# A change to a kernel

A Trainium2 kernel in raw Bass. Each change is traced through the code before it is run; then its result is given, and at the end why.

## The inputs

From the reference program:

~~~python
kernel_name = 'mk_gnn_preln_d4_gnn_r8_1c03f0'
~~~

The reference program's inputs, by name, type and shape:

~~~text
x: float32 [12500, 64]
src: int32 [200000]
dst: int32 [200000]
edge_attr_32: float32 [200000, 32]
edge_type_16: int32 [200000]
L0_gnn_weight: float32 [16, 64, 64]
L0_gnn_h_bias: float32 [64]
L0_gnn_loop_weight: float32 [64, 64]
L1_gnn_W: float32 [64, 128]
L1_gnn_b: float32 [64]
L2_gnn_W1: float32 [160, 128]
L2_gnn_b1: float32 [128]
L2_gnn_W2: float32 [128, 64]
L2_gnn_b2: float32 [64]
L2_gnn_Wn: float32 [64, 64]
L2_gnn_bn: float32 [64]
L3_gnn_u: float32 [256, 64]
L3_gnn_W1: float32 [96, 128]
L3_gnn_b1: float32 [128]
L3_gnn_W2: float32 [192, 64]
L3_gnn_b2: float32 [64]
~~~

## The kernel

This version passes the check below. Parts that the changes do not touch are left out, as marked.

~~~python
from contextlib import ExitStack
import concourse.bass as bass
from concourse import mybir
F32 = mybir.dt.float32
BF16 = mybir.dt.bfloat16
I32 = mybir.dt.int32
ALU = mybir.AluOpType
ACT = mybir.ActivationFunctionType
AX = mybir.AxisListType
DVE_ENGINE = mybir.EngineType.DVE
SP_ENGINE = mybir.EngineType.SP
ACT_ENGINE = mybir.EngineType.Activation
PE_ENGINE = mybir.EngineType.PE
P = 128
D = 64
FE = 32
# ... lines 17 to 19 left out
N = 12500
E = 200000
KW = 7
BLK = P * KW
NB = -(-N // BLK)
NPAD = NB * BLK
ACC_W = NPAD + P
PAIRS = NB // 2
TILES = 4
GE = P * TILES
PER = 8
SLOTS = 4
ITERS = -(-E // (GE * PER))
G = ITERS * PER
CH = -(-G // P)
PAD_DST = -1000000.0
MAX_PASSES = -(-N // P)
EPS = 1e-5
assert NB % 2 == 0 and GE == 512
def gnn_program(nc, x, src, dst, edge_attr, edge_type, w_rel, b_rel, w_loop, w_sum, b_sum,
                w1_mlp, b1_mlp, w2_mlp, b2_mlp, wn_mlp, bn_mlp, w1_lin, b1_lin, w2_lin, b2_lin, out):
    rel_table = nc.dram_tensor("rel_table", [NPAD * RELS, D], F32).ap()
    h1_table = nc.dram_tensor("h1_table", [NPAD, D], F32).ap()
    snd_table = nc.dram_tensor("snd_table", [NPAD, H], F32).ap()
    rcv_table = nc.dram_tensor("rcv_table", [ACC_W, H], F32).ap()
    h3_table = nc.dram_tensor("h3_table", [NPAD, D], F32).ap()
    with ExitStack() as ctx:
        def sb(name, shape, dt=F32, scope=ctx):
            return scope.enter_context(nc.sbuf_tensor(name, shape, dt))
        held = []
        def sem(name):
            held.append(nc.alloc_semaphore(name=name))
            return held[-1]
        def end_phase():
            nc.clear_and_free_semaphores(held)
            held.clear()
# ... lines 56 to 62 stand in the diff
        schedule = sb("schedule", [1, NB + 1], I32)
        passes = sb("passes", [1, 1], I32)
        share = sb("share", [P, NB, KW])
        iota = sb("iota", [P, P])
        window_iota = sb("window_iota", [P, P])
        ident = sb("ident", [P, P])
        ident_bf = sb("ident_bf", [P, P], BF16)
        wc1 = sb("wc1", [D + 1, D])
        wc2 = sb("wc2", [DEG + 1, D + 2 * H])
# ... lines 72 to 77 left out
        w_edge = sb("w_edge", [P, TILES * H])
# ... lines 79 to 93 left out
def setup(nc, sem, env):
# ... lines 95 to 99 left out
    w_edge, acc, base_row, passes = env["w_edge"], env["acc"], env["base_row"], env["passes"]
    zeroed = sem("setup_zeroed")
    const_ready = sem("setup_const_ready")
    loaded = sem("setup_loaded")
# ... lines 104 to 110 left out
    with ExitStack() as scope:
        def sb(name, shape, dt=F32):
            return scope.enter_context(nc.sbuf_tensor(name, shape, dt))
        raw_dst = sb("raw_dst", [P, CH, GE], I32)
        raw_src = sb("raw_src", [P, CH, GE], I32)
        raw_typ = sb("raw_typ", [P, CH, GE], I32)
        dst_f = sb("dst_f", [P, CH, GE])
        src_f = sb("src_f", [P, CH, GE])
        row_f = sb("row_f", [P, CH, GE])
        off_f = sb("off_f", [P, CH, GE])
        real = sb("real", [P, CH, GE])
        bad = sb("bad", [P, CH, GE])
        first = sb("first", [P, CH])
        base_f = sb("base_f", [P, CH])
# ... lines 125 to 130 left out
        base_wide = sb("base_wide", [P, CH, NB])
        block_end = sb("block_end", [P, 1])
        iteration = sb("iteration", [NB, G])
        touched = sb("touched", [NB, G])
        ready = sb("ready", [NB, 1])
        turn_ps = [scope.enter_context(nc.psum_tensor(f"turn_ps{i}", [P, 512], F32)) for i in range(4)]
        row_ps = scope.enter_context(nc.psum_tensor("row_ps", [P, 512], F32))
# ... lines 138 to 142 left out
        full_blocks = N // BLK
        tail_parts = (N - full_blocks * BLK) // KW
        tail_nodes = N - full_blocks * BLK - tail_parts * KW
        lists = [(env["rel_dst"], off_f), (env["idx_src"], src_f), (env["idx_rel"], row_f)]
        with nc.Block() as block:
            @block.gpsimd
            def _(pool):
                nc.gpsimd.memset(raw_dst[:, CH - 1, :], int(PAD_DST)).then_inc(zeroed, 1)
                nc.gpsimd.memset(raw_src[:, CH - 1, :], 0).then_inc(zeroed, 1)
                nc.gpsimd.memset(raw_typ[:, CH - 1, :], 0).then_inc(zeroed, 1)
# ... lines 153 to 162 left out
                nc.gpsimd.iota(iteration[:, :].rearrange("b (i g) -> b i g", g=PER), [[1, ITERS], [0, PER]],
# ... lines 164 to 167 left out
            def _(sp):
                loads = []
                sp.wait_ge(zeroed, 7)
                for raw, edges in ((raw_dst, dst), (raw_src, src), (raw_typ, edge_type)):
                    loads.append((raw[:, 0:CH - 1, :],
                                  edges[0:full_rows].rearrange("(c g e) -> g c e", g=P, e=GE)))
                    loads.append((raw[0:tail_rows, CH - 1, :],
                                  edges[full_rows:full_rows + tail_rows * GE].rearrange("(g e) -> g e", e=GE)))
                    loads.append((raw[tail_rows:tail_rows + 1, CH - 1, 0:tail_edges],
                                  edges[E - tail_edges:E].rearrange("(a e) -> a e", a=1)))
# ... lines 178 to 182 left out
                loads.append((xs[tail_parts:tail_parts + 1, full_blocks, 0:tail_nodes * D],
                              x[N - tail_nodes:N, :].rearrange("(a k) f -> a (k f)", a=1)))
                bias = lambda b: b.rearrange("(a f) -> a f", a=1)
# ... lines 186 to 190 left out
                loads.append((wp0[D:D + 1, 0:D], bias(env["b_rel"])))
                loads.append((w_sum_raw[:, :], env["w_sum"]))
                loads.append((wc1[D:D + 1, :], bias(env["b_sum"])))
# ... lines 194 to 196 left out
                loads.append((wc2[D:D + 1, 0:D], bias(env["bn_mlp"])))
                loads.append((wc2[D:D + 1, D + H:], bias(env["b1_mlp"])))
                for u in range(TILES):
                    loads.append((w_edge[FE * u:FE * u + FE, H * u:H * u + H], env["w1_mlp"][2 * D:, :]))
                loads.append((wp2[:, :], env["w2_mlp"]))
                loads.append((wc2[DEG:DEG + 1, 0:D], bias(env["b2_mlp"])))
                loads.append((wc3[0:D, :], env["w2_lin"][0:D, :]))
                loads.append((wc3[D:D + 1, :], bias(env["b2_lin"])))
                loads.append((wp3a[0:D + FE, :], env["w1_lin"]))
                loads.append((wp3a[D + FE:D + FE + 1, :], bias(env["b1_lin"])))
                loads.append((wp3b[:, :], env["w2_lin"][D:, :]))
                for to, of in loads:
                    sp.dma_start(to, of).then_inc(loaded, 16)
                sp.wait_ge(loaded, 16 * len(loads))
                sp.sem_inc(loaded, 1)
            n_loads = 9 + 3 + 12 + TILES + 7
            all_loaded = 16 * n_loads + 1
            @block.vector
            def _(dve):
                done = [0]
                def link(ins):
                    done[0] += 1
                    ins.then_inc(chain, 1)
                    dve.wait_ge(chain, done[0])
# ... lines 221 to 223 left out
                dve.wait_ge(loaded, all_loaded)
# ... lines 225 to 227 left out
                link(nc.vector.scalar_tensor_tensor(out=row_f[:, :, :], in0=src_f[:, :, :],
                                                    scalar=float(RELS), in1=row_f[:, :, :],
                                                    op0=ALU.mult, op1=ALU.add))
                link(nc.vector.tensor_scalar(base_f[:, :], dst_f[:, :, 0], 0.0, float(N - 1), ALU.is_lt,
# ... lines 232 to 234 left out
                def spread(t):
                    return t[:, :].unsqueeze(2).to_broadcast([P, CH, GE])
# ... lines 237 to 240 left out
                link(nc.vector.scalar_tensor_tensor(out=bad[:, :, :], in0=off_f[:, :, :], scalar=float(P),
# ... lines 242 to 245 left out
                nc.vector.tensor_scalar(passes[:, :], fast[0:1, :], float(1 - MAX_PASSES), float(MAX_PASSES),
                                        ALU.mult, ALU.add)
                link(nc.vector.tensor_scalar(base_f[:, :], first[:, :], fast[:, 0:1], None, ALU.mult))
                link(nc.vector.tensor_copy(base_wide[:, :, :],
                                           base_f[:, :].unsqueeze(2).to_broadcast([P, CH, NB])))
                nc.vector.tensor_tensor(off_f[:, :, :], dst_f[:, :, :], spread(base_f),
                                        ALU.subtract).then_inc(lists_ready, 1)
                link(nc.vector.tensor_copy(w0_parts[:, 0, :], w0[:, :]))
                link(nc.vector.tensor_tensor(w0[:, :], w0[:, :], w0_parts[:, 0, :], ALU.subtract))
                link(nc.vector.tensor_copy(w0_parts[:, 1, :], w0[:, :]))
                nc.vector.tensor_tensor(w0_parts[0:D, 2, :], w0[0:D, :], w0_parts[0:D, 1, :], ALU.subtract)
# ... lines 257 to 263 stand in the diff
                nc.vector.tensor_reduce(ready[:, :], touched[:, :], AX.X, ALU.max).then_inc(ready_made, 1)
                dve.wait_ge(turned, len(lists) * CH + 3)
                nc.vector.tensor_copy(wc1[0:D, :], w_ps[0:D, 0:D])
                nc.vector.tensor_copy(wp1[0:D, 0:D], w_ps[0:D, D:2 * D])
                nc.vector.memset(wp1[DEG:DEG + 1, D:D + 1], 1.0)
                nc.vector.memset(schedule[:, 0:1], 0)
                dve.wait_ge(turned, len(lists) * CH + 4)
                nc.vector.tensor_copy(schedule[:, 1:NB + 1], sum_ps[0:1, 64:64 + NB])
            @block.tensor
            def _(pe):
# ... lines 274 to 277 left out
                for a, (_, laid) in enumerate(lists):
                    for c in range(CH):
                        n = a * CH + c
                        if n >= 4:
                            pe.wait_ge(evacuated, n - 3)
                        view = laid[:, c, :].rearrange("g (p u) -> g u p", u=TILES)
                        for u in range(TILES):
# ... lines 285 to 287 left out
                for c in range(CH):
                    last = nc.tensor.matmul(row_ps[0:NB, c * P:(c + 1) * P], base_wide[:, c, :], ident[:, :],
# ... lines 290 to 294 left out
                                        ident[0:D, 0:D]).then_inc(turned, 1)
                pe.wait_ge(ready_made, 1)
                nc.tensor.matmul(sum_ps[0:1, 64:64 + NB], ready[:, :], ident[0:NB, 0:NB], start=True,
                                 stop=True).then_inc(turned, 1)
            @block.scalar
            def _(act):
                for n in range(len(lists) * CH):
                    to, c = lists[n // CH][0], n % CH
# ... lines 303 to 312 stand in the diff
def first_nodes(nc, sem, xs, w0_parts, table, ident):
    step = sem("first_step")
    var_ready = sem("first_var_ready")
    std_ready = sem("first_std_ready")
    h_ready = sem("first_h_ready")
    turn_begun = sem("first_turn_begun")
    turned = sem("first_turned")
    high_ready = sem("first_high_ready")
# ... lines 321 to 329 left out
    with ExitStack() as scope:
        def sb(n, shape, dt=F32):
            return scope.enter_context(nc.sbuf_tensor("first_" + n, shape, dt))
        def ps(n, shape):
            return scope.enter_context(nc.psum_tensor("first_" + n, shape, F32))
# ... lines 335 to 345 left out
        row_ps = [ps(f"row_ps{i}", [P, 1024]) for i in range(2)]
        with nc.Block() as block:
            @block.tensor
            def _(pe):
                pe.sem_inc(turned, 2)
                pe.sem_inc(own_ready, 1)
                pe.sem_inc(rows_ready, 2 * KW)
                with pe.Fori(0, PAIRS) as q:
                    for s in range(2):
# ... lines 355 to 357 left out
                        pe.sem_inc(turn_begun, 1)
# ... lines 359 to 365 left out
                        def project(to, k, c0, c1):
                            nodes = slice(k * P, (k + 1) * P)
                            nc.tensor.matmul(to, ht_ab[s][:, nodes], w0_parts[:, 0, c0:c1], start=True,
                                             stop=False)
                            nc.tensor.matmul(to, ht_ab[s][:, nodes], w0_parts[:, 1, c0:c1], start=False,
                                             stop=False)
                            return nc.tensor.matmul(to, ht_ac[s][:, nodes], w0_parts[:, 2, c0:c1],
# ... lines 373 to 376 left out
                        for k in range(KW):
                            slot = (s * KW + k) % 2
                            pe.wait_ge(rows_copied, b * KW + k + 1)
                            for c in range(0, RELS * D, 512):
                                last = project(row_ps[slot][:, c:c + 512], k, D + c, D + c + 512)
                            last.then_inc(rows_ready, 1)
            @block.scalar
            def _(act):
                act.sem_inc(rows_copied, 2)
# ... lines 386 to 389 left out
                with act.Fori(0, PAIRS) as q:
                    for s in range(2):
# ... lines 392 to 394 left out
                        nc.scalar.copy(ht_ab[s][0:D, :], ht_ps[0:D, 0:BLK]).then_inc(high_ready, 1)
                        for k in range(KW):
# ... lines 397 to 399 left out
                            nc.scalar.copy(rows[slot][:, :], row_ps[slot][:, :]).then_inc(rows_copied, 1)
# ... lines 401 to 403 left out
            def _(pool):
                with pool.Fori(0, PAIRS) as q:
                    for s in range(2):
# ... lines 407 to 409 left out
                        pool.sem_inc(copy_begun, 1)
                        nc.gpsimd.tensor_copy(ht_ac[s][0:D, :], ht_ab[s][0:D, :]).then_inc(high_copied, 1)
            @block.vector
            def _(dve):
                dve.sem_inc(own_added, 1)
                dve.sem_inc(low_ready, 1)
                def linker(b, at):
                    done = [at]
                    def link(ins):
                        done[0] += 1
                        ins.then_inc(step, 1)
                        dve.wait_ge(step, b * STEPS + done[0])
                    return link
                def normalise(q, s):
# ... lines 424 to 427 left out
                    dve.sem_inc(var_ready, 1)
# ... lines 429 to 434 left out
                    dve.sem_inc(h_ready, 1)
                def split(q, s):
# ... lines 437 to 445 left out
                    dve.sem_inc(low_ready, 1)
# ... lines 447 to 462 left out
                dve.sem_inc(var_ready, 1)
                add_own(NB - 1)
            @block.sync
            def _(sp):
                to = table.rearrange("(b p k r) f -> b k p (r f)", p=P, k=KW, r=RELS)
                for s in range(2):
                    sp.sem_inc(stored[s], 16)
                with sp.Fori(0, PAIRS) as q:
                    for s in range(2):
                        b = q * 2 + s
                        for k in range(KW):
                            slot = (s * KW + k) % 2
                            sp.wait_ge(rows_copied, b * KW + k + 3)
                            sp.dma_start(to[bass.ds(b, 1), k].rearrange("a p f -> (a p) f"),
                                         rows[slot][:, :]).then_inc(stored[slot], 16)
                for s in range(2):
                    sp.wait_ge(stored[s], 16 * KW * PAIRS + 16)
# ... lines 480 to 486 left out
def layer_phase(nc, sem, layer, env):
    name = f"layer{layer}_"
    mlp = layer == 2
    final = layer == 3
    nxt = layer + 1
    acc = env["hidden_acc"] if mlp else env["acc"]
# ... lines 493 to 497 left out
    xs, rel_dst, edge_attr, out = env["xs"], env["rel_dst"], env["edge_attr"], env["out"]
    width = H if mlp else D
    sums = D + FE + 1 if layer == 0 else width
    idx_in = [sem(name + f"idx_in{g}") for g in range(PER)]
    gather_begun = sem(name + "gather_begun")
    branch_begun = sem(name + "branch_begun")
# ... lines 504 to 509 left out
    if layer in (0, 2):
        attr_in = [sem(name + f"attr_in{g}") for g in range(PER)]
    if layer == 0:
        attr_ready = sem(name + "attr_ready")
    if mlp:
        rcv_in = [sem(name + f"rcv_in{g}") for g in range(PER)]
# ... lines 516 to 520 left out
    SLOT_PER, SLOT, DONE = 1, 1 + PER - SLOTS, 1 + PER
# ... lines 522 to 541 left out
    with ExitStack() as scope:
        def sb(n, shape, dt=F32):
            return scope.enter_context(nc.sbuf_tensor(name + n, shape, dt))
        def ps(n, shape=(P, 512), dt=F32):
            return scope.enter_context(nc.psum_tensor(name + n, list(shape), dt))
        idx_slot = [sb(f"idx{g}", [P, TILES], I32) for g in range(PER)]
        msg = [sb(f"msg{g}", [P, TILES, P if layer == 0 else width]) for g in range(PER)]
        sel = [sb(f"sel{j}", [P, TILES, P]) for j in range(SLOTS)]
        attr = [sb(f"attr{j}", [P, TILES * FE]) for j in range(SLOTS)] if layer in (0, 2) else None
        sum_ps = [ps(f"sum_ps{i}") for i in range(2)]
        if mlp:
            sel_bf = [sb(f"sel_bf{j}", [P, TILES, P], BF16) for j in range(SLOTS)]
            sel_t = [sb(f"sel_t{i}", [P, TILES * P]) for i in range(2)]
            attr_t = [sb(f"attr_t{i}", [P, P]) for i in range(2)]
            rcv = [sb(f"rcv{j}", [P, H]) for j in range(SLOTS)]
            flip_ps = ps("flip_ps")
            sel_ps = flip_ps[:, 0:TILES * P // 2].bitcast(BF16)
            attr_ps = flip_ps[:, TILES * P // 2:TILES * P // 2 + P]
# ... lines 560 to 570 left out
        rows = sb("rows", [P, 2, KW * H]) if nxt == 2 else None
        zero_rows = sb("zero_rows", [P, H]) if nxt == 2 else None
        post_ps = ps("post_ps")
        own_ps = ps("own_ps") if not final else None
        ht_ps = ps("ht_ps") if not final else None
        row_ps = [ps(f"row_ps{i}") for i in range(2)] if nxt == 2 else None
        lin_ps = ps("lin_ps", (P, 1024)) if final else None
        out_w = D + 1 if nxt == 2 else D
        stores = 2 if nxt == 2 else 1
# ... lines 580 to 601 stand in the diff
                    with eng.If(lo < hi):
                        with eng.Fori(lo, hi) as i:
                            edges(p, nc.s_assert_within(
                                i, min_val=0, max_val=ITERS - 1,
                                skip_runtime_bounds_check_because="the schedule ends at ITERS"))
                    with eng.If(p == n_passes - 1):
                        nodes(b)
                if each_pass:
                    each_pass(p)
        with nc.Block() as block:
            @block.gpsimd
            def _(pool):
                of = table[0] if mlp else table
                with pool.Fori(0, load_passes(pool)) as p:
                    with pool.Fori(0, ITERS) as i:
                        n = p * ITERS + i
                        for g in range(PER):
                            pool.wait_ge(idx_in[g], n * 16 + 16)
                            pool.wait_ge(summed, n * PER + g + SLOT_PER)
                            pool.sem_inc(gather_begun, 1)
                            for u in range(TILES):
# ... lines 623 to 627 left out
            def _(sp):
                full = E // GE
                tail_parts = (E - full * GE) // TILES
                groups = edge_attr[0:full * GE, :].rearrange("(g p u) f -> g p (u f)", p=P, u=TILES)
                def load_idx(i, g):
                    sp.dma_start(idx_slot[g][:, :],
                                 idx[:, bass.ds((i * PER + g) * TILES, TILES)]).then_inc(idx_in[g], 16)
                def load_attr(n, i, g, base):
                    j = g % SLOTS
                    sp.wait_ge(flipped if mlp else attr_ready, n * PER + g + 1)
                    if (ITERS - 1) * PER + g < full:
                        at = nc.s_assert_within(i * PER + g, min_val=0, max_val=full - 1,
                                                skip_runtime_bounds_check_because="i is below ITERS")
                        sp.dma_start(attr[j][:, :],
                                     groups[bass.ds(at, 1)].rearrange("a p f -> (a p) f")
                                     ).then_inc(attr_in[g], 16)
                    else:
                        sp.sem_inc(branch_begun, 1)
                        with sp.If(i < ITERS - 1):
                            safe = nc.s_assert_within(
                                i * PER + g, min_val=0, max_val=full - 1,
                                skip_runtime_bounds_check_because="i is below the last iteration")
                            sp.dma_start(attr[j][:, :],
                                         groups[bass.ds(safe, 1)].rearrange("a p f -> (a p) f")
                                         ).then_inc(attr_in[g], 16)
                        with sp.Else():
                            if (ITERS - 1) * PER + g == full:
                                sp.dma_start(attr[j][0:tail_parts, :],
                                             edge_attr[full * GE:E, :].rearrange("(p u) f -> p (u f)",
                                                                                 u=TILES)
                                             ).then_inc(attr_in[g], 16)
                            else:
                                sp.dma_start(attr[j][:, :], groups[full - 1]).then_inc(attr_in[g], 16)
                    if mlp:
                        sp.wait_ge(pre_ready, n * PER + g + 1)
                        sp.dma_start(rcv[j][:, :],
# ... lines 664 to 678 stand in the diff
                            if attr is None:
# ... lines 680 to 689 stand in the diff
                sp.sem_inc(branch_begun, 1)
            @block.scalar
            def _(act):
                if mlp:
                    act.sem_inc(flip_ready, 1)
                act.sem_inc(stored, 16 * stores)
                if layer == 0:
                    act.sem_inc(attr_ready, SLOTS)
                    for g in range(PER):
                        nc.scalar.activation(msg[g][:, :, D + FE:D + FE + 1],
                                             ident[:, 0:TILES].unsqueeze(2), ACT.Copy, bias=1.0, scale=0.0)
                if not final:
                    act.sem_inc(ht_ready, 1)
                if nxt == 2:
                    act.sem_inc(rows_copied, 2)
                def place_attr(n, g):
                    j = g % SLOTS
                    act.wait_ge(attr_in[g], n * 16 + 16)
                    act.wait_ge(summed, n * PER + g + SLOT_PER)
                    nc.scalar.copy(msg[g][:, :, D:D + FE],
                                   attr[j][:, :].rearrange("p (u f) -> p u f", u=TILES)).then_inc(attr_ready, 1)
                def copy_flipped(n, g):
                    act.wait_ge(flipped, n * PER + g + 1 + SLOTS)
                    act.wait_ge(pre_ready, n * PER + g + 3)
                    nc.scalar.copy(attr_t[g % 2][:, :], attr_ps)
                    nc.scalar.copy(sel_t[g % 2][:, :], sel_ps).then_inc(flip_ready, 1)
                def relu(n, g):
                    act.wait_ge(pre_added, n * PER + g + DONE)
                    nc.scalar.activation(msg[g][:, :, :], msg[g][:, :, :], ACT.Relu).then_inc(relu_ready, 1)
                def edges(p, i):
                    n = p * ITERS + i
                    if layer == 0:
                        for g in range(PER):
# ... lines 723 to 734 stand in the diff
                    at = bass.ds(b * BLK, BLK)
                    nc.scalar.copy(stage[0:stage_rows, :], acc[0:stage_rows, at]).then_inc(staged, 1)
                    if final:
                        act.wait_ge(lin_ready, b + 1)
                        half = BLK // 2
                        nc.scalar.copy(lin[:, :].rearrange("p (t c) -> p t c", t=2),
                                       lin_ps[:, :].rearrange("p (t c) -> p t c", t=2)[:, :, 0:half]
                                       ).then_inc(lin_copied, 1)
                        act.wait_ge(x_posted, b + 1)
                        act.sem_inc(branch_begun, 1)
                        with act.If(b < NB - 1):
                            safe = nc.s_assert_within(b, min_val=0, max_val=NB - 2,
                                                      skip_runtime_bounds_check_because="it is tested")
# ... lines 748 to 758 left out
                    for t, windows in enumerate(halves):
                        w0, cols = windows[0] * P, len(windows) * P
                        act.wait_ge(turned, b * 2 + t + 1)
                        nc.scalar.copy(ht[0:D, w0:w0 + cols], ht_ps[0:D, 0:cols]).then_inc(ht_ready, 1)
                    if nxt == 2:
                        act.wait_ge(stored, 16 * stores * (b + 1))
                        for k in range(KW):
                            act.wait_ge(rows_ready, b * KW + k + 1)
                            nc.scalar.copy(rows[:, :, k * H:(k + 1) * H],
                                           row_ps[k % 2][:, 0:2 * H].rearrange("p (t f) -> p t f", t=2)
                                           ).then_inc(rows_copied, 1)
                        act.wait_ge(rows_copied, (b + 1) * KW + 2)
                        for t in range(2):
# ... lines 772 to 781 stand in the diff
                    tail_full = (N - n0) // KW
                    tail_nodes = N - n0 - tail_full * KW
                    act.dma_start(out[n0:n0 + tail_full * KW, :].rearrange("(p k) f -> p (k f)", k=KW),
                                  xs[0:tail_full, NB - 1, :]).then_inc(stored, 16)
                    act.dma_start(out[N - tail_nodes:N, :].rearrange("(a k) f -> a (k f)", a=1),
                                  xs[tail_full:tail_full + 1, NB - 1, 0:tail_nodes * D]).then_inc(stored, 16)
                    total += 1
                if nxt == 2:
                    act.wait_ge(zero_ready, 1)
                    act.dma_start(next_table[1][NPAD:ACC_W, :], zero_rows[:, :]).then_inc(stored, 16)
# ... lines 792 to 794 left out
            def _(dve):
# ... lines 796 to 806 left out
                dve.sem_inc(acc_added, 2)
                if mlp:
                    dve.sem_inc(pre_added, PER)
                dve.wait_ge(shifted, 1)
                dve.wait_ge(cleared, 1)
                def select(n, i, g):
                    j = g % SLOTS
                    dve.wait_ge(summed, n * PER + g + SLOT)
                    rel = rel_dst[:, bass.ds((i * PER + g) * TILES, TILES)]
                    nc.vector.tensor_tensor(sel[j][:, :, :], rel.unsqueeze(2).to_broadcast([P, TILES, P]),
                                            window_iota[:, :].unsqueeze(1).to_broadcast([P, TILES, P]),
                                            ALU.is_equal).then_inc(sel_ready, 1)
                    if mlp:
                        dve.wait_ge(sel_ready, (n * PER + g) * 2 + 1)
                        nc.vector.tensor_copy(sel_bf[j][:, :, :], sel[j][:, :, :]).then_inc(sel_ready, 1)
                def add_sender(n, g):
                    dve.wait_ge(pre_ready, n * PER + g + 1 + SLOTS)
                    dve.wait_ge(gathered[g], (n + 1) * TILES * 16)
                    rows_of = msg[g][:, :, :].rearrange("p u f -> p (u f)")
                    nc.vector.tensor_tensor(rows_of, pre_ps[g % 2][:, :], rows_of, ALU.add).then_inc(pre_added, 1)
                def add_sums(n, g, base):
                    dve.wait_ge(summed, n * PER + g + DONE)
                    dve.wait_ge(acc_added, n * PER + g + 2)
                    to = acc[0:sums, bass.ds(base, P)]
# ... lines 831 to 853 stand in the diff
                    xb = xs[:, bass.ds(b, 1), :].rearrange("p a (k f) -> p (a k) f", k=KW)
                    done = [0]
                    def link(ins):
                        done[0] += 1
                        ins.then_inc(step, 1)
                        dve.wait_ge(step, b * steps + done[0])
                    if nxt == 2:
                        dve.wait_ge(rows_copied, b * KW + 2)
# ... lines 862 to 868 left out
                    if nxt == 2:
                        link(nc.vector.tensor_scalar(share_b, add[:, :, D:D + 1], 1.0, None, ALU.max))
                        dve.sem_inc(branch_begun, 1)
                        link(nc.vector.reciprocal(share_b, share_b))
                    if mlp:
# ... lines 874 to 877 left out
                    dve.sem_inc(x_posted, 1)
# ... lines 879 to 881 left out
                    dve.sem_inc(var_ready, 1)
# ... lines 883 to 887 left out
                        out=h[:, :, :], in0=xc[:, :, :], scalar=0.0,
                        in1=rstd[:, :].unsqueeze(2).to_broadcast([P, KW, D]), op0=ALU.max,
                        op1=ALU.mult).then_inc(h_ready, 1)
                    dve.wait_ge(own_ready, b + 1)
                    link(nc.vector.tensor_tensor(xb, xb, own_ps[:, 0:KW * D].rearrange(
                        "p (k f) -> p k f", k=KW), ALU.add))
                    dve.sem_inc(own_added, 1)
                def next_window(p):
# ... lines 896 to 905 stand in the diff
                if mlp:
                    pe.sem_inc(flipped, SLOTS)
                    pe.sem_inc(pre_ready, SLOTS)
                def flip(n, g):
                    j = g % SLOTS
                    pe.wait_ge(sel_ready, (n * PER + g) * 2 + 2)
                    pe.wait_ge(attr_in[g], n * 16 + 16)
                    pe.wait_ge(flip_ready, n * PER + g + 1)
                    for u in range(TILES):
                        nc.tensor.transpose(sel_ps[:, u * P:(u + 1) * P], sel_bf[j][:, u, :], ident_bf[:, :])
                    nc.tensor.transpose(attr_ps, attr[j][:, :], ident[:, :]).then_inc(flipped, 1)
                def hidden(n, g):
                    j = g % SLOTS
                    pe.wait_ge(flip_ready, n * PER + g + 2)
                    pe.wait_ge(rcv_in[g], n * 16 + 16)
                    pe.wait_ge(pre_added, n * PER + g + DONE - 2)
                    nc.tensor.matmul(pre_ps[g % 2][:, :], attr_t[g % 2][:, :], w_edge[:, :], start=True,
                                     stop=False)
                    for u in range(TILES):
                        last = nc.tensor.matmul(pre_ps[g % 2][:, u * H:(u + 1) * H],
                                                sel_t[g % 2][:, u * P:(u + 1) * P], rcv[j][:, :],
                                                start=False, stop=u == TILES - 1)
                    last.then_inc(pre_ready, 1)
                def sum_up(n, g):
                    j = g % SLOTS
                    pe.wait_ge(acc_added, n * PER + g + 1)
                    if mlp:
                        pe.wait_ge(relu_ready, n * PER + g + 1)
                    else:
                        pe.wait_ge(sel_ready, n * PER + g + 1)
                        pe.wait_ge(gathered[g], (n + 1) * TILES * 16)
                    if layer == 0:
                        pe.wait_ge(attr_ready, n * PER + g + 1 + SLOTS)
                    for u in range(TILES):
                        lhs = msg[g][:, u, 0:sums]
                        last = nc.tensor.matmul(sum_ps[g % 2][0:sums, 0:P], lhs, sel[j][:, u, :], start=u == 0,
                                                stop=u == TILES - 1)
                    last.then_inc(summed, 1)
                def edges(p, i):
# ... lines 945 to 964 stand in the diff
                    if final:
                        half = BLK // 2
                        for t in range(2):
                            last = nc.tensor.matmul(lin_ps[:, t * 512:t * 512 + half], weights[0:k_rows, :],
                                                    stage[0:k_rows, t * half:(t + 1) * half], start=True,
                                                    stop=True)
                        last.then_inc(lin_ready, 1)
                        pe.wait_ge(lin_copied, b + 1)
# ... lines 973 to 981 left out
                    for t, windows in enumerate(halves):
                        pe.wait_ge(ht_ready, b * 2 + t + 1)
                        pe.sem_inc(turn_begun, 1)
# ... lines 985 to 989 left out
                    for k in range(KW):
                        last = nc.tensor.matmul(own_ps[:, k * D:(k + 1) * D], ht[:, k * P:(k + 1) * P],
                                                own_weights[:, 0:D], start=True, stop=True)
                    last.then_inc(own_ready, 1)
                    if nxt != 2:
                        return
                    for k in range(KW):
                        pe.wait_ge(rows_copied, b * KW + k + (2 if k == 0 else 1))
# ... lines 998 to 1004 stand in the diff
def kernel(**inputs):
    import numpy as _np
    import concourse.bacc as _bacc
    from concourse import mybir as _mybir
    from concourse.bass_utils import run_bass_kernel_spmd as _run
    nc = _bacc.Bacc("TRN2", target_bir_lowering=False, num_devices=1)
    arrays, args = {}, []
    for name in _INS:
# ... lines 1013 to 1016 left out
    out = nc.dram_tensor("out_0_dram", (N, D), _mybir.dt.float32, kind="ExternalOutput").ap()
# ... lines 1018 to 1020 left out
~~~

## The check

Each version is built for the chip and then run in the instruction-level simulator with its race detector on. The run must end, and the outputs must be finite and agree with the reference within bounds. A version can fail by a data race, a semaphore race, a deadlock, NaN or inf, wrong values, a read of memory that it has not written, or a refusal by the build. The simulator fills memory that was never written with NaN and refuses most reads of bytes that still belong to an earlier tile. The race detector takes semaphore waits and drains, with what follows from them, as order. Queue order serves between TensorE's matmuls and transposes, except in the row-tile case below; on another engine it does not order a compute instruction's write after an earlier compute instruction's read, whatever the distance. It also counts as data races, when nothing orders them, two engines on one PSUM bank and 32-partition quadrant, reads included; two matmuls from different row tiles of one tiling mode into one bank and quadrant; and two Pool instructions in which different Q7 cores both read or both write the same 16 partitions, the cores being counted from each operand's start partition. A wait on an engine's compute instruction covers its earlier compute instructions. Most reads of SBUF or PSUM bytes last written under another tensor's name are refused, padding included.

## Change 1, to the kernel above

~~~diff
--- before.py
+++ after.py
@@ -56,7 +56,7 @@
             nc.all_engine_barrier()
         xs = sb("xs", [P, NB, KW * D])
         acc = sb("acc", [P, ACC_W])
-        rel_dst = sb("rel_dst", [P, G * TILES])
+        rel_dst = sb("rel_dst", [P, (G + PER) * TILES])
         idx_src = sb("idx_src", [P, (G + PER) * TILES], I32)
         idx_rel = sb("idx_rel", [P, (G + PER) * TILES], I32)
         base_row = sb("base_row", [1, CH * P], I32)
@@ -257,7 +257,8 @@
                 nc.vector.tensor_copy(w0_parts[D:P, 2, :], w0_parts[D:P, 0, :])
                 nc.vector.tensor_copy(wp0[0:D, :], ident[0:D, 0:D])
                 dve.wait_ge(turned, len(lists) * CH + 1)
-                nc.vector.tensor_copy(base_row[:, :], row_ps[0:1, 0:CH * P])
+                link(nc.vector.tensor_copy(base_row[:, :], row_ps[0:1, 0:CH * P]))
+                nc.vector.memset(base_row[:, G:G + PER], P)
                 link(nc.vector.scalar_tensor_tensor(out=touched[:, :], in0=row_ps[0:NB, 0:G],
                                                     scalar=block_end[0:NB, 0:1], in1=iteration[:, :],
                                                     op0=ALU.is_lt, op1=ALU.mult))
@@ -303,10 +304,10 @@
                     groups = min(P, G - c * P)
                     act.wait_ge(turned, n + 1)
                     turned_lists = turn_ps[n % 4][:, :].rearrange("p (u g) -> p u g", u=TILES)
-                    if c == 0 and n > 0:
-                        nc.scalar.copy(
+                    if c == 0:
+                        nc.scalar.activation(
                             to[:, G * TILES:(G + PER) * TILES].rearrange("p (g u) -> p u g", u=TILES),
-                            turned_lists[:, :, 0:PER])
+                            turned_lists[:, :, 0:PER], ACT.Copy, bias=float(-P) if n == 0 else 0.0)
                     nc.scalar.copy(
                         to[:, c * GE:c * GE + groups * TILES].rearrange("p (g u) -> p u g", u=TILES),
                         turned_lists[:, :, 0:groups]).then_inc(evacuated, 1)
@@ -580,22 +581,17 @@
         steps = {0: 9, 1: 12, 2: 10, 3: 1}[layer]
         halves = [range(0, 4), range(4, KW)]
         out_blocks = out[0:(NB - 1) * BLK, :].rearrange("(b p k) f -> b p (k f)", p=P, k=KW)
-        def after(i):
-            return nc.s_assert_within(i + 1, min_val=1, max_val=ITERS - 1,
-                                      skip_runtime_bounds_check_because="a branch tests it")
         def load_passes(eng):
             return eng.value_load(env["passes"][0:1, 0:1], min_val=1, max_val=MAX_PASSES)
-        def load_bases(engine_type, p, group, count=PER):
+        def load_bases(engine_type, p, group, count=PER, highest=N - 1):
             _, values = nc.values_load_multi_w_load_instructions(
                 env["base_row"][0:1, bass.ds(group, count)], engines=[engine_type], min_val=0, max_val=N - 1)
-            return [nc.s_assert_within(v + p * P, min_val=0, max_val=N - 1,
+            return [nc.s_assert_within(v + p * P, min_val=0, max_val=highest,
                                        skip_runtime_bounds_check_because="the table is zero where p is not")
                     for v in values]
-        def run(eng, engine_type, edges, nodes, start_pass=None, each_pass=None):
+        def run(eng, engine_type, edges, nodes, each_pass=None):
             n_passes = load_passes(eng)
             with eng.Fori(0, n_passes) as p:
-                if start_pass:
-                    start_pass(p)
                 with eng.Fori(0, NB) as b:
                     _, (lo, hi) = nc.values_load_multi_w_load_instructions(
                         env["schedule"][0:1, bass.ds(b, 2)], engines=[engine_type], min_val=0, max_val=ITERS)
@@ -664,15 +660,16 @@
                                      table[1][bass.ds(base, P), :]).then_inc(rcv_in[g], 16)
                 for g in range(PER):
                     load_idx(0, g)
+                if attr is not None:
+                    bases = load_bases(SP_ENGINE, 0, 0, SLOTS) if mlp else [None] * SLOTS
+                    for g in range(SLOTS):
+                        load_attr(0, 0, g, bases[g])
+                    sp.sem_inc(branch_begun, 1)
                 with sp.Fori(0, load_passes(sp)) as p:
-                    if attr is not None:
-                        bases = load_bases(SP_ENGINE, p, 0, SLOTS) if mlp else [None] * SLOTS
-                        for g in range(SLOTS):
-                            load_attr(p * ITERS, 0, g, bases[g])
-                        sp.sem_inc(branch_begun, 1)
                     with sp.Fori(0, ITERS) as i:
                         n = p * ITERS + i
-                        bases = load_bases(SP_ENGINE, p, i * PER + SLOTS) if mlp else [None] * PER
+                        bases = load_bases(SP_ENGINE, p, i * PER + SLOTS, highest=NPAD) if mlp else [None] * PER
+                        following = sp.snap((i + 1) % ITERS)
                         for g in range(PER):
                             sp.wait_ge(gathered[g], (n + 1) * TILES * 16)
                             load_idx(i + 1, g)
@@ -680,10 +677,8 @@
                                 continue
                             if g + SLOTS < PER:
                                 load_attr(n, i, g + SLOTS, bases[g])
-                            elif g == PER - 3:
-                                with sp.If(i < ITERS - 1):
-                                    for h in range(SLOTS):
-                                        load_attr(n + 1, after(i), h, bases[PER - SLOTS + h])
+                            else:
+                                load_attr(n + 1, following, g + SLOTS - PER, bases[g])
                 n_passes = load_passes(sp)
                 for g in range(PER):
                     sp.wait_ge(idx_in[g], n_passes * (ITERS * 16) + 16)
@@ -723,12 +718,7 @@
                             place_attr(n, g)
                     if mlp:
                         for t in range(PER):
-                            if t + 2 < PER:
-                                copy_flipped(n, t + 2)
-                            if t == PER - 1:
-                                with act.If(i < ITERS - 1):
-                                    copy_flipped(n + 1, 0)
-                                    copy_flipped(n + 1, 1)
+                            copy_flipped(n + (t + 2) // PER, (t + 2) % PER)
                             relu(n, t)
                 def nodes(b):
                     act.wait_ge(block_final, b + 1)
@@ -772,10 +762,10 @@
                             to = next_table[t][0:NPAD, :].rearrange("(b p k) f -> b p (k f)", p=P, k=KW)
                             act.dma_start(to[bass.ds(b, 1)].rearrange("a p f -> (a p) f"),
                                           rows[:, t, :]).then_inc(stored, 16)
-                def start_pass(p):
-                    copy_flipped(p * ITERS, 0)
-                    copy_flipped(p * ITERS, 1)
-                run(act, ACT_ENGINE, edges, nodes, start_pass if mlp else None)
+                if mlp:
+                    copy_flipped(0, 0)
+                    copy_flipped(0, 1)
+                run(act, ACT_ENGINE, edges, nodes)
                 total = NB * stores + stores
                 if final:
                     n0 = (NB - 1) * BLK
@@ -831,23 +821,22 @@
                     nc.vector.tensor_tensor(to, to, sum_ps[g % 2][0:sums, 0:P], ALU.add).then_inc(acc_added, 1)
                 def edges(p, i):
                     n = p * ITERS + i
-                    if not mlp:
+                    if mlp:
+                        for t in range(PER):
+                            add_sender(n, t)
+                            select(n + (t + 3) // PER, i + (t + 3) // PER, (t + 3) % PER)
+                            if t == 0:
+                                bases = load_bases(DVE_ENGINE, p, i * PER)
+                            else:
+                                add_sums(n, t - 1, bases[t - 1])
+                        add_sums(n, PER - 1, bases[PER - 1])
+                    else:
                         select(n, i, 0)
-                    bases = load_bases(DVE_ENGINE, p, i * PER)
-                    for t in range(PER + (1 if mlp else 0)):
-                        ahead = t + (2 if mlp else 1)
-                        if ahead < PER:
-                            select(n, i, ahead)
-                        if mlp and t == PER - 2:
-                            with dve.If(i < ITERS - 1):
-                                select(n + 1, after(i), 0)
-                                select(n + 1, after(i), 1)
-                        if mlp and t < PER:
-                            add_sender(n, t)
-                        if not mlp:
+                        bases = load_bases(DVE_ENGINE, p, i * PER)
+                        for t in range(PER):
+                            if t + 1 < PER:
+                                select(n, i, t + 1)
                             add_sums(n, t, bases[t])
-                        elif t >= 1:
-                            add_sums(n, t - 1, bases[t - 1])
                     dve.wait_ge(acc_added, (n + 1) * PER + 2)
                 def nodes(b):
                     dve.sem_inc(block_final, 1)
@@ -896,10 +885,10 @@
                     nc.vector.tensor_scalar(window_iota[:, :], window_iota[:, :], float(P), None,
                                             ALU.add).then_inc(shifted, 1)
                     dve.wait_ge(shifted, p + 2)
-                def start_pass(p):
-                    select(p * ITERS, 0, 0)
-                    select(p * ITERS, 0, 1)
-                run(dve, DVE_ENGINE, edges, nodes, start_pass if mlp else None, next_window)
+                if mlp:
+                    for g in range(3):
+                        select(0, 0, g)
+                run(dve, DVE_ENGINE, edges, nodes, next_window)
             @block.tensor
             def _(pe):
                 pe.sem_inc(summed, PER)
@@ -945,20 +934,9 @@
                     n = p * ITERS + i
                     for t in range(PER):
                         if mlp:
-                            if t + 2 < PER:
-                                flip(n, t + 2)
-                            if t + 1 < PER:
-                                hidden(n, t + 1)
-                            else:
-                                with pe.If(i < ITERS - 1):
-                                    flip(n + 1, 0)
-                                    flip(n + 1, 1)
-                                    hidden(n + 1, 0)
+                            flip(n + (t + 2) // PER, (t + 2) % PER)
+                            hidden(n + (t + 1) // PER, (t + 1) % PER)
                         sum_up(n, t)
-                def start_pass(p):
-                    flip(p * ITERS, 0)
-                    flip(p * ITERS, 1)
-                    hidden(p * ITERS, 0)
                 def nodes(b):
                     sums_at, weights, k_rows = stage, sum_weights, D + 1 if layer == 0 else stage_rows
                     pe.wait_ge(staged, b + 1)
@@ -998,7 +976,11 @@
                         nc.tensor.matmul(row_ps[k % 2][:, 0:2 * H],
                                          ht[:, k * P:(k + 1) * P], own_weights[:, D:D + 2 * H],
                                          start=True, stop=True).then_inc(rows_ready, 1)
-                run(pe, PE_ENGINE, edges, nodes, start_pass if mlp else None)
+                if mlp:
+                    flip(0, 0)
+                    flip(0, 1)
+                    hidden(0, 0)
+                run(pe, PE_ENGINE, edges, nodes)
 _INS = ["x", "src", "dst", "edge_attr_32", "edge_type_16", "L0_gnn_weight", "L0_gnn_h_bias",
         "L0_gnn_loop_weight", "L1_gnn_W", "L1_gnn_b", "L2_gnn_W1", "L2_gnn_b1", "L2_gnn_W2", "L2_gnn_b2",
         "L2_gnn_Wn", "L2_gnn_bn", "L3_gnn_W1", "L3_gnn_b1", "L3_gnn_W2", "L3_gnn_b2"]
~~~

### Trace

1. The diff, hunk by hunk.
 - `rel_dst` grows by PER groups (128 B per partition).
 - `base_row` copy is linked, and columns 392:400 are set to 128.
 - The scalar tail copy becomes an `activation` Copy, now also for n == 0 with bias -128.
 - `after` goes; `load_bases` gains `highest`; `run` loses `start_pass`.
 - SP: the attr and rcv prologue moves before the pass loop. Next-iteration loads lose their `If` and use `following`.
 - ACT: `copy_flipped` runs ahead unconditionally, with a prologue before `run`.
 - DVE: `select` leads by three groups instead of two, unconditionally, and add_sender comes first.
 - `start_pass` of DVE becomes three selects.
 - PE: `flip` and `hidden` run ahead unconditionally, with a prologue before `run`.

2. Constants: NB = 14, NPAD = 12544, ACC_W = 12672, ITERS = 49, G = 392, CH = 4, MAX_PASSES = 98, full = 390. `passes` is 1 (fast) or 98.

3. `base_row` is [1, 512] I32, so 392:400 fits. The copy carries `link`, whose wait stands before the memset, so the two writes are ordered. The memset is followed by a linked `scalar_tensor_tensor`, and a wait on that covers it.

4. Is the value 128 right? In the slow mode `base_f` is `first * fast` = 0, so a base is p*128. Group 392 + h stands for group h of pass p+1, whose base is (p+1)*128 = 128 + p*128. Its greatest value is 128 + 97*128 = 12544 = `highest`, and rows 12544:12672 of the receiver table are the `zero_rows` store. In the fast mode the row block 128:256 is read and its sums are never used. The values agree.

5. Does the -128 copy match the window? `select` at i = 48 reads `rel_dst` groups 392..394, columns up to 395*4 = 1580 of 1600. It compares with `window_iota` of pass p, before `next_window` adds 128. (dst - 128) == iota + p*128 is the comparison of pass p+1. These columns come from `turned_lists[:, :, 0:PER]` of n = 0, c = 0. Copy with an immediate bias is already used on `msg`. Correct.

6. `next_window` writes `window_iota` after a select has read it, on the same engine. The last select of an iteration is at t = 7. It precedes `add_sums(n, 6)` and `add_sums(n, 7)`, and `dve.wait_ge(acc_added, (n + 1) * PER + 2)` covers it.

7. Four `sel` slots with a lead of three. For group m, `select` waits summed >= m + 5. With the initial 8 that asks for m - 3 finished sums, so the sum of m - 4 is complete. That sum follows `flip(m-4)` on PE, so `sel_bf` is free as well. The prologue asks for at most 7, below 8.

8. Can the new order close a cycle? At step t DVE runs add_sender(t), which needs hidden(t), issued on PE at step t-1 before sum_up(t-1). hidden(t) needs add_sender(t-2) and copy_flipped(t). copy_flipped(t) needs flip(t) and hidden(t-2). flip(t+1) needs select(t+1), made at DVE step t-2, and copy_flipped(t). select(t+3) needs sum_up(t-1), which needs relu(t-1) and add_sums(t-3), both from earlier steps. Every edge points backward.

9. The same at the last step. At n = last, t = 7, PE runs flip(n+1, 1) and hidden(n+1, 0), and ACT runs copy_flipped(n+1, 1). All are matched, and the DVE selects 0..2 of n+1 have their slots freed by sums 4..6. No hang there.

10. SP loads: for m = 8(n+1)+h the wait is `flipped` (or `attr_ready`) >= m + 1, which means group m - 4 has been used. The rcv load likewise waits on `pre_ready`. At g = 7, h = 3 this needs flip and hidden of group 7 of n, which PE issues before sum_up(n, 7). These are free of cycles and of write-after-read trouble. `following` is (48+1) % 49 = 0 on the last trip, within `full`. The Trainium skill does not say how the builder lowers a remainder.

11. Who waits for the loads of the very last trip? The removed code had `with sp.If(i < ITERS - 1):` around them, and every load issued was then consumed. Now, on the last trip of the last pass, SP issues four loads: `load_attr(n + 1, following, 0..3, ...)`.

12. Layer 0: each adds 16 to attr_in[0..3], reaching total*16 + 16. The only waiter is `act.wait_ge(attr_in[g], n * 16 + 16)` in `place_attr`, whose last n is total-1, asking total*16. So nobody waits for the extra 16 on four semaphores.

13. Layer 2: flip(n+1, 0) and flip(n+1, 1) wait attr_in[0] and attr_in[1]; hidden(n+1, 0) waits rcv_in[0]. attr_in[2], attr_in[3], rcv_in[1], rcv_in[2] and rcv_in[3] have no waiter for their last 16.

14. Does the tail of SP close it? After the loops it has `n_passes = load_passes(sp)`, then `sp.wait_ge(idx_in[g], n_passes * (ITERS * 16) + 16)` for each g, and `sp.sem_inc(branch_begun, 1)`. The line numbers leave no room for another wait. This tail drains the idx prefetches, which also run one iteration past the end, and names no attr or rcv semaphore. Completion of the idx DMAs does not order the h = 3 prefetches, which SP issues after its last idx load: the Trainium skill's DMA page says completion is not FIFO per issuing engine, and only the full increment shows that data has landed.

15. What follows? `end_phase` runs `nc.clear_and_free_semaphores(held)`. The late increment of attr_in[3] is not ordered before that clear by any printed wait. The `attr` buffers also leave scope, so the DMA's SBUF write is unordered against layer 1's tensors in those bytes. Lines 792 to 794 are on ACT and left out; the printed ACT code concerns `stored`. Whether the block's end or the clear waits for outstanding DMAs is not shown.

16. Ranking: the arithmetic, windows, slots and liveness all close. The open fault is the set of unwaited prefetches, first met at the end of layer 0, where the semaphore clear comes before any reuse of the memory. The forecast is a semaphore race, with a data race on the reused `attr` bytes as the second reading. A pass remains possible if the phase end drains DMAs.

Verdict before the run: it fails with a semaphore race (chance of passing: 27 in 100).

### Result

The version failed with a semaphore race.

~~~text
SemaphoreRace: Pool (I-2266) clears semaphore 126:layer0_attr_in3 from 800 to 0 but is not ordered after these increments of it, which may then land after it:
  SP (I-1458) (incremented it to 800)
~~~

## Trying a fix

Steps 11, 12 and 14 found it. The message's 800 is 49 * 16 + 16 on layer0_attr_in3: SP's unwaited prefetch (I-1458), cleared by Pool (I-2266). As one cure, SP's tail must also wait for all four attr semaphores and layer 2's four rcv semaphores, which step 13 counted.

~~~diff
--- before.py
+++ after.py
@@ -683,4 +683,8 @@
                 for g in range(PER):
                     sp.wait_ge(idx_in[g], n_passes * (ITERS * 16) + 16)
+                    if attr is not None and g < SLOTS:
+                        sp.wait_ge(attr_in[g], n_passes * (ITERS * 16) + 16)
+                    if mlp and g < SLOTS:
+                        sp.wait_ge(rcv_in[g], n_passes * (ITERS * 16) + 16)
                 sp.sem_inc(branch_begun, 1)
             @block.scalar
~~~

Each of the semaphores `attr_in[0..3]` and `rcv_in[0..3]` gets one prologue load and one load per trip, so the waits ask exactly for the final count, and every late landing precedes the clear. Their issue needs only groups that PE or ACT finish anyway, so no cycle arises. Memory use is unchanged. Layers 2 and 3 had not been reached, so a fault of the longer lead there could still show. Chance of passing: 85 in 100.

The patched version passed the check.

The run confirms, in the simulator and not on a chip, that the tail waits suffice. They cure the fault and keep the change; SP gives up only leaving with those loads in flight. "must also wait for all four" is too wide: in layer 2 PE already waits for the last loads on `attr_in[0]`, `attr_in[1]` and `rcv_in[0]`, and in layer 0 the message names only `layer0_attr_in3`. In "Layers 2 and 3", layer 3 has no longer lead: `mlp` holds for layer 2 alone.

## Why change 1 failed

The earlier kernel was protected by `with sp.If(i < ITERS - 1):`, under which every load issued was later waited for.

The deciding rule is the message's, and the Trainium skill's DMA page supports it: only the full increment shows that the data landed, and completion is not FIFO per issuing engine. By that page a chip is exposed too. A late increment could spoil a cleared semaphore, and a late write could land in `attr` bytes reused by the next layer; not run.

The trace in hindsight. The forecast was right, and for the real cause. Steps 11 to 14 decided it.

Step 15 left open whether the phase end drains DMAs; the message settles that the clear is not ordered after this one. The pass of the patched version settles the remainder doubt of step 10 and the liveness of steps 8 and 9 for the simulator, in the fast mode: the 800 of the message counts one pass, so no printed run shows the step from one pass to the next. No run showed step 15's second fault, a late write into reused `attr` bytes; the added waits cover it as well.

To carry over. When a guard on a prefetch's last trip is removed, count each DMA semaphore's final value against its highest wait. Every SP prefetch left without a consumer must still be covered by a wait for the full count, its own or that of a later DMA of the same queue on the same SDMA engines, ordered before the semaphores are cleared and the buffers freed.
